# A change to a kernel

A Trainium2 kernel in raw Bass. Each change is traced through the code before it is run; then its result is given, and at the end why.

## The inputs

From the reference program:

~~~python
kernel_name = 'mk_decoder_postln_d1_seqx_r4_f1f54d'
~~~

The reference program's inputs, by name, type and shape:

~~~text
x: float32 [2, 512, 1024]
ctx_4096: float32 [2, 1024, 1024]
L0_attn_qkv_w: float32 [12288, 1024]
L0_attn_out_w: float32 [1024, 4096]
L0_attn_gate_w: float32 [4096, 1024]
L0_attn_norm_w: float32 [4096]
L0_xattn_x1_scale: float32 [1]
L0_xattn_x1_zp: float32 [1]
L0_xattn_x2_scale: float32 [1]
L0_xattn_x2_zp: float32 [1]
L0_ffn_up: float32 [16, 64, 256]
L0_ffn_down: float32 [16, 256, 64]
L0_ffn_perm: int32 [1024]
~~~

## The kernel

This version passes the check below. Parts that the changes do not touch are left out, as marked.

~~~python
import concourse.bass as bass
from concourse import mybir
from contextlib import ExitStack
F32 = mybir.dt.float32
F16 = mybir.dt.float16
BF16 = mybir.dt.bfloat16
I32 = mybir.dt.int32
ALU = mybir.AluOpType
ACT = mybir.ActivationFunctionType
P = 128
B, S, D = 2, 512, 1024
KT = D // P
# ... lines 13 to 15 left out
NG = H // GH
HT = S // 2
CTX = 1024
FH, FD, FM = 16, 64, 256
FP = FH * FD // P
HALF = 512
W_SCALE = 64.0
G_SCALE = 1.0 / 16.0
EPS = 1e-5
Q_MAX = 255.0
Q_MID = 128.0
ROUND = 1.5 * 2.0 ** 23
# ... lines 28 to 34 stand in the diff
UNITS = (0, 1, 2, 3)
LATE_BLOCKS = (5, 1)
CTX_BLOCKS = (0, 4, 2, 6)
AHEAD = 2
LAG = 3
BEHIND = 3
STAGGER = (1, 1)
SCORE_GROUPS = ((0,), (1, 3), (2,))
S_OFF = {0: 0, 1: S, 3: 2 * S - P, 2: 2 * S}
N_SCORES = sum(S - P * j for j in range(ST))
SEMAPHORES = (
    ["const_in", "ones_set", "quant_set", "x_hi", "x_lo", "w_hi", "w_lo", "sig", "silu", "qkv_hi", "qkv_lo",
# ... lines 47 to 53 stand in the diff
    + [f"raw_in{i}" for i in range(NSTAGE)] + [f"raw_out{i}" for i in range(NSTAGE)]
    + [f"decay_in{i}" for i in range(2)]
    + [f"gathered{b}_{p}" for b in range(B) for p in range(FP)]
)
HELD = ("held", 0)
class Ring:
    def __init__(self, slots, free_at):
        self.slots, self.free_at, self.at = list(slots), free_at, 0
    def take(self):
        assert any(self.free_at[slot] is not HELD for slot in self.slots)
        while self.free_at[self.slots[self.at]] is HELD:
            self.at = (self.at + 1) % len(self.slots)
        slot, self.at = self.slots[self.at], (self.at + 1) % len(self.slots)
        token, self.free_at[slot] = self.free_at[slot], HELD
        return slot, slot, token
# ... lines 69 to 72 left out
class Plan:
    def __init__(self):
        self.steps, self.value = [], {}
        self.bank_free = [None] * 8
        self.ring, self.main_ring, self.aring = (Ring(r, self.bank_free) for r in (range(3), range(3, 7), range(7, 8)))
# ... lines 78 to 83 left out
        self.t_mm, self.t_seeded, self.t_p7, self.t_u3, self.t_c22, self.s7_free = {}, None, None, None, None, None
# ... lines 85 to 91 left out
        self.ssq_done, self.acc_done = ("ones_set", 1), {}
        self.ctx_done, self.stash = [None, None], None
        self.row_done, self.row_free = [None, None], None
        self.q1n_free, self.q1t_free = {}, {}
        self.x2_stored, self.x2_over = [[], []], [None, None]
# ... lines 97 to 103 stand in the diff
        return name, self.value[name]
    def add(self, kind, **fields):
        fields["kind"] = kind
        self.steps.append(fields)
        return fields
    def load(self, b, s):
        i, slot, free = self.raw.take()
        self.add("load", b=b, s=s, slot=slot, free=free)
        return i, self.tick(f"raw_in{slot}", 16)
    def load_ffn_weights(self, free):
        for name in ("up", "down"):
            self.add("ffn_load", name=name, free=free)
            self.ffn_w = self.tick("ffn_in", 16)
    def stash_scale(self):
        item = self.stash = self.unsplit.pop(0)
        self.add("stash_scale", slot=item["slot"], landed=item["landed"])
        item["scaled"] = self.tick("ctx_scaled")
    def stash_round(self):
        item = self.stash
        _, b, i = item["what"]
        clamped = self.tick("ctx_clamped")
        self.add("stash_round", b=b, i=i, slot=item["slot"], scaled=item["scaled"], clamped=clamped,
                 done=self.tick("stashed"))
# ... lines 127 to 131 left out
    def load_pair(self, what):
# ... lines 133 to 136 left out
        self.unsplit.append(dict(what=what, slot=slot, landed=landed))
    def split_pair(self, part):
        item = self.unsplit[0]
        wp = self.pairs_split % 2
        if part == 0:
            item["ready"] = {}
            item["s1"], item["s2"], item["s4"] = (self.tick("pair_sum") for _ in range(3))
# ... lines 144 to 152 left out
        if len(item["ready"]) == 7:
            self.pair_slot_free[item["slot"]] = self.tmp_free = lo
            self.pairs_split += 1
            self.unsplit.pop(0)
    def split_vo(self, part):
# ... lines 158 to 166 left out
        if part == 1:
            self.pair_slot_free[item["slot"]] = lo
            self.unsplit.pop(0)
    def product(self, i, b=None):
        wps = [self.pairs % 2] if b is None else [self.pairs % 2, 1 - self.pairs % 2]
        block, x, bank = PRODUCTS[i]
        free = {1: self.bank_free[0], 7: self.bank_free[2], 2: self.t_seeded, 6: self.t_seeded, 5: self.t_u3,
                4: self.t_u3, 3: self.t_c22}[i]
# ... lines 175 to 177 left out
        mm = self.t_mm[i] = self.tick("prod_mm")
# ... lines 179 to 183 left out
    def seed(self):
        self.add("seed", mm=self.t_mm[1], free=self.bank_free[1])
        self.t_seeded = self.tick("seeded")
    def copy_p7(self):
        self.add("copy_p7", mm=self.t_mm[7], free=self.s7_free)
        self.t_p7 = self.tick("p7_copied")
    def add_u3(self):
        self.add("u3", mm=self.t_mm[6], p7=self.t_p7)
        self.t_u3 = self.tick("u3")
    def add_c22(self):
        self.add("c22", mm=self.t_mm[5])
        self.t_c22 = self.tick("c22")
    def result(self, r):
        place, sign = ((0, 1.0), (1, 1.0), (2, -1.0), (None, -1.0))[r]
        return self.t_c22 if r == 3 else self.t_mm[(2, 3, 4)[r]], place, sign
    def release(self, place, token):
        if place is None:
            self.s7_free = token
        else:
            self.bank_free[place] = token
    def gate_out(self, r):
        done, place, sign = self.result(r)
        self.add("gate_out", r=r, done=done, place=place, sign=sign, free=self.gate_free[r // 2])
        self.gate_done[r // 2] = self.tick("gate_sig")
        self.release(place, self.gate_done[r // 2])
    def silu(self, done, place, sign, dst, dst_free):
        gi = self.sig_at % 2
        self.sig_at += 1
        st = self.add("silu", done=done, place=place, sign=sign, gi=gi, sig_free=self.sig_free[gi], sig=self.tick("sig"),
                      silu=self.tick("silu"), dst=dst, free=dst_free if isinstance(dst_free, list) else [dst_free],
# ... lines 214 to 216 left out
    def qk_out(self, which, r):
        done, place, sign = self.result(r)
# ... lines 219 to 222 left out
    def kv_out(self, b, r):
        done, place, sign = self.result(r)
# ... lines 225 to 231 left out
    def v_out(self, r):
        done, place, sign = self.result(r)
# ... lines 234 to 242 left out
        (_, bank0, free0), (_, bank1, free1) = self.main_ring.take(), self.main_ring.take()
        return dict(b=b, banks=(bank0, bank1), free=(free0, free1), mm=[None, None])
    def part_v(self, v, part):
# ... lines 246 to 248 left out
        before = (v["free"][0], v["free"][1], v.get("copied"), v.get("sub"))[part]
        mm = self.tick("v_mm")
# ... lines 251 to 262 left out
    def end_v(self, v, half):
        bank = v["banks"][half]
        done = self.silu(v["mm"][half], bank, 1.0, ("v", v["b"], half), self.v_hl_free[v["b"]])
# ... lines 266 to 277 left out
        st = self.add("scores", h=h, b=b, qk=max(self.qk_done[(name, unit // 2, b)] for name in ("q", "k")),
                      s_free=self.s_free, decay=self.decay_ready[h % 2], parts=[])
        for _ in SCORE_GROUPS:
# ... lines 281 to 288 left out
    def attend(self, n, unit):
        h, b = n * GH + unit // 2, unit % 2
        i, bank, free = self.aring.take()
        gi = self.sig_at % 2
        self.sig_at += 1
        st = self.add("attend", h=h, b=b, bank=bank, free=free, s=self.s_ready, v=self.v_done[b][h % GH], gi=gi,
                      mm=self.tick("attend_mm"), sq_free=self.sig_free[gi], sq=self.tick("sq"),
# ... lines 296 to 303 left out
    def out(self, n, b, s, half):
        i, bank, free = self.main_ring.take()
        st = self.add("out", n=n, b=b, s=s, half=half, bank=bank, free=free, w=self.vo_ready[1] if n < NG - 1 else self.late_ready,
                      gated=max(self.g_done[(i, b)] for i in range(GH)), mm=self.tick("out_mm"),
                      before=self.acc_done.get((b, s, half)))
# ... lines 309 to 320 left out
    def context_row(self, b):
        st = self.add("context_row", b=b, ready=self.ctx_done[b], row_free=self.row_free, parts=[])
        for _ in range(2):
            i, bank, free = self.ring.take()
            part = dict(bank=bank, free=free, mm=self.tick("row_mm"))
            self.row_done[b] = self.tick("row")
            self.ring.give(i, self.row_done[b])
            st["parts"].append(part)
# ... lines 329 to 332 left out
        st = self.add("normalise", b=b, s=s, rstd=("rstd", self.steps_rstd(b, s)), shift=self.tick("shift"))
# ... lines 334 to 336 left out
    def rows_tile(self, b, s):
        i, bank, free = self.ring.take()
        st = self.add("row_scale", b=b, s=s, bank=bank, free=free, ssq=self.ssq_done, mm=self.tick("norm_mm"),
                      var=self.tick("norm_var"))
        rs = self.tick("norm_rstd")
        self.ring.give(i, st["var"])
        j, landed = self.load(b, s)
        yield
        st = self.add("residual", b=b, s=s, slot=j, rs=rs, landed=landed, acc=self.acc_done[(b, s, 1)])
        done = self.tick("resid")
        self.raw.give(j, done)
        for x1 in self.norm(s, b, done):
            yield
        j, slot, free = self.raw.take()
        st = self.add("quantise", b=b, s=s, slot=slot, free=free, x=x1, scaled=self.tick("q1_scaled"),
                      clamped=self.tick("q1_clamped"), dst_free=self.q1n_free[(b, s % 2)])
# ... lines 353 to 355 left out
        i, bank, free = self.ring.take()
        st = self.add("q1_transpose", b=b, s=s, bank=bank, free=free, q1n=q1n, mm=self.tick("q1_tmm"),
                      dst_free=self.q1t_free[(b, s % 2)])
        self.q1n_free[(b, s % 2)] = st["mm"]
        q1t = self.tick("q1_t")
        self.ring.give(i, q1t)
# ... lines 362 to 364 left out
        i, bank, free = self.ring.take()
        st = self.add("row_sum", b=b, s=s, bank=bank, free=free, q1t=q1t, ctx=self.ctx_done[b],
                      mm=self.tick("rsum_mm"), rsum=self.tick("rsum"), row=self.row_done[b])
        self.ring.give(i, st["rsum"])
        rowed = self.tick("rowed")
        st = self.add("ctx_product", b=b, s=s, rowed=rowed, parts=[])
        for _ in range(2):
            i, bank, free = self.ring.take()
            part = dict(bank=bank, free=free, mm=self.tick("x_mm"))
            done = self.tick("x_acc")
            self.ring.give(i, done)
            st["parts"].append(part)
        self.q1t_free[(b, s % 2)] = part["mm"]
        for x2 in self.norm(s, b, done):
            yield
        j, slot, free = self.raw.take()
        st = self.add("x2_store", b=b, s=s, slot=slot, free=free, x2=x2, parts=[])
        for _ in range(2):
            i, bank, bfree = self.ring.take()
            part = dict(bank=bank, free=bfree, mm=self.tick("t_mm"), copy=self.tick("t_copy"))
            self.ring.give(i, part["copy"])
            st["parts"].append(part)
        stored = self.tick(f"raw_out{slot}", 16)
        self.raw.give(j, stored)
        self.x2_stored[b].append(stored)
        self.x2_over[b] = part["mm"]
    def rows_phase(self, b):
        tiles, at = [self.rows_tile(b, s) for s in range(ST)], 0
        while tiles:
            for s, tile in enumerate(list(tiles)):
# ... lines 395 to 400 left out
                yield
            at += 1
            if self.row_done[b] is None and at > 3:
                self.context_row(b)
# ... lines 405 to 411 stand in the diff
            yield
        def up_half(p, mc):
            two = [self.ring.take() for _ in range(2)]
            st = self.add("up", b=b, p=p, mc=mc, banks=[t[1] for t in two], free=[t[2] for t in two], x=got[p],
                          w=self.ffn_w, mm=[self.tick("up_mm") for _ in range(2)], slots=[], h_free=[])
            for a in range(2):
                slot = self.h_at % NH
                self.h_at += 1
                st["slots"].append(slot)
                st["h_free"].append(self.h_free[slot])
                gelu = self.tick("gelu")
                self.ring.give(two[a][0], gelu)
                self.h_free[slot] = HELD
                hs[(p, a, mc)] = (slot, gelu)
        def down_half(p, mc):
            if mc == 0:
                ys[p] = self.ring.take()
            i, bank, free = ys[p]
            st = self.add("down", b=b, p=p, mc=mc, bank=bank, free=free, slots=[], h=[])
            for a in range(2):
                slot, gelu = hs.pop((p, a, mc))
                st["slots"].append(slot)
                st["h"].append(gelu)
                st["mm"] = self.h_free[slot] = self.tick("down_mm")
            if mc == 1:
# ... lines 437 to 479 stand in the diff
                      mean=self.tick("mean"), mean2=self.tick("mean2"), var=self.tick("var"), var_c=self.tick("var_c"),
                      inv=self.tick("inv"))
        rs = self.tick("rs")
        self.ring.give(totals[0][0], st["mean"])
        self.ring.give(totals[1][0], st["inv"])
        yield
        for p in range(FP + BEHIND):
            if p < FP:
                self.add("last_shift", b=b, p=p, mean=st["mean"])
# ... lines 489 to 494 left out
def main_part(plan):
# ... lines 496 to 505 left out
    def load_next():
        if items:
            plan.load_pair(items.pop())
# ... lines 509 to 560 left out
    def product_pair(kind, n, slots, order=(1, 7, 2, 6, 5, 4, 3), b=None):
# ... lines 562 to 588 left out
    for n in range(NG):
        first, last, stashing = n == 0, n == NG - 1, 0 < n <= B * KT // 2
# ... lines 591 to 618 left out
        }, (1, 2, 7, 6, 5, 4, 3) if first else (1, 7, 2, 6, 5, 4, 3))
# ... lines 620 to 625 left out
        } if first else {
# ... lines 627 to 633 left out
        } if last else {
# ... lines 635 to 640 left out
        }, (1, 2, 6, 7, 5, 4, 3) if not first else (1, 7, 2, 6, 5, 4, 3))
        if not first:
            plan.load_decay(n * GH)
            plan.load_decay(n * GH + 1)
        if last:
# ... lines 646 to 650 left out
        } if first else {
# ... lines 652 to 656 left out
        if not first:
# ... lines 658 to 664 left out
    plan.late_slot = 1 - plan.unsplit[0]["slot"]
    plan.late_units_free = plan.pair_slot_free[plan.late_slot]
    product_pair("kv", n, {"p7": out(6, 7), "p3": out(8, 9)}, (1, 2, 6, 7, 5, 4, 3), 0)
    plan.first_mm = dict(plan.t_mm)
    plan.load_ctx(0, {x: plan.first_mm[i] for i, (_, x, _) in PRODUCTS.items()})
# ... lines 670 to 676 left out
def final_part(plan):
    n = NG - 1
    products_over = plan.t_mm[3]
    for slot in range(NSTAGE):
        plan.raw.free_at[slot] = plan.tmp_free if slot == 4 else plan.pair_slot_free[slot // 2]
# ... lines 682 to 686 left out
    def run(*phases, until):
        done = set()
        while not until(done):
            for phase, steps in phases:
                for _ in range(steps):
                    if phase not in done and not until(done):
                        try:
                            next(phase)
                        except StopIteration:
                            done.add(phase)
    def some(phase, steps):
        for _ in range(steps):
            next(phase, None)
    plan.load_ctx(1, {x: plan.t_mm[i] for i, (_, x, _) in PRODUCTS.items()})
    plan.load_ffn_weights(products_over)
    rows = [plan.rows_phase(b) for b in range(B)]
    plan.q1n_free = {(0, i): max(plan.gate_free) for i in range(GH)}
# ... lines 704 to 711 left out
    plan.row_free = plan.qk_free
    plan.q1t_free = {(b, i): plan.qk_free for b in range(B) for i in range(2)}
    some(rows[0], 4)
    plan.attend(n, 3)
    plan.q1n_free.update({(1, i): max(plan.gate_free) for i in range(GH)})
    for j in range(8, 16):
        some(rows[0], 1)
        out(n, j)
    plan.ring.join(plan.main_ring)
# ... lines 721 to 727 stand in the diff
    some(rows[1], 4)
    for _ in range(FP):
        next(ffn[0])
        next(rows[1])
    run((rows[1], 2), (ffn[0], 1), until=lambda done: rows[1] in done)
    plan.sum_free[1] = [plan.q1n_free[(0, 0)], plan.q1n_free[(0, 1)]]
    some(ffn[0], 3)
    some(ffn[1], FP)
    run((ffn[0], 1), until=lambda done: plan.all_up[0])
    run((ffn[0], 1), (ffn[1], 1), until=lambda done: ffn[0] in done)
    run((ffn[1], 1), until=lambda done: ffn[1] in done)
def make_plan():
    plan = Plan()
# ... lines 741 to 743 left out
class Chip:
    def __init__(self, nc, stack, dram):
# ... lines 746 to 748 left out
        self.sem = {n: stack.enter_context(nc.semaphore(n)) for n in SEMAPHORES}
# ... lines 750 to 758 left out
        self.s7 = sb("p7_copy", [P, S], F32)
# ... lines 760 to 762 left out
        self.decay_sb = [sb(f"decay_sb{i}", [P, S], F32) for i in range(2)]
# ... lines 764 to 767 left out
        self.ones32 = sb("ones32", [P, P], F32)
# ... lines 769 to 775 left out
        self.x2p = [a[:, :, :].rearrange("p t d -> p (t d)").rearrange("p (k s) -> p k s", k=KT) for a in self.acc]
# ... lines 777 to 779 left out
        self.ctx_block = [[half[b][i].bitcast(BF16) for i in CTX_BLOCKS] for b in range(B)]
        self.ctx_q = [[self.ctx_block[b][k // 2][:, k % 2 * 4:k % 2 * 4 + 4] for k in range(KT)] for b in range(B)]
        ffn = self.wp[:, :, :, :, :].rearrange("p w n c m -> p (w n c m)").bitcast(F32)
        self.up_sb, self.down_sb = (ffn[:, i * 2 * D:(i + 1) * 2 * D] for i in range(2))
        self.vo_late = [half[0][i] for i in LATE_BLOCKS]
# ... lines 785 to 791 stand in the diff
        self.t2_32 = k_flat.bitcast(F32)
        self.ctx_row = [self.t1_32[:, b * D:(b + 1) * D] for b in range(B)]
        self.q1_t = [[k_flat[:, i * D:(i + 1) * D].bitcast(BF16).rearrange("p (k s) -> p k s", k=KT)
                      for i in (2 * b, 2 * b + 1)] for b in range(B)]
        self.q1_n = [[self.gates[:, i, b].bitcast(BF16) for i in range(2)] for b in range(B)]
        self.sums = ([t[:, :] for t in self.sig32], [self.gates[:, i, 0] for i in range(2)])
# ... lines 798 to 803 left out
        self.banks = [stack.enter_context(nc.psum_tensor(f"bank{i}", [P, HALF], F32)) for i in range(8)]
# ... lines 805 to 841 left out
    def x_source(self, block):
        first, last = slice(0, QT), slice(QT, KT)
        return {0: (self.x2p[0][:, first, :], 1.0, "xm_in0", 16), 1: (self.x2p[0][:, last, :], 1.0, "xm_in3", 16),
                2: (self.t1_32, 1.0, "x_t1", 1), 3: (self.x2p[1][:, last, :], 1.0, "xm_in2", 16),
                4: (self.t2_32, -1.0, "x_t2", 1), 5: (self.x2p[1][:, first, :], 1.0, "x_t3", 1),
                6: (self.x2p[0][:, last, :], 1.0, "x_t4", 1)}[block]
    def placed(self, place):
        return self.s7[:, :] if place is None else self.banks[place][:, :]
    def split_targets(self, st):
        dst = st["dst"]
        if dst[0] == "kv":
            _, b, r = dst
# ... lines 854 to 856 left out
        return [(slice(0, S), self.split_target(dst))]
    def split_target(self, dst):
        if dst[0] == "v":
            return [self.v_hl[:, dst[2], n, dst[1]].rearrange("p i g d -> p (i g d)") for n in range(2)]
        if dst[0] == "v_unit":
            return [self.v_units[dst[1]][:, n * S:(n + 1) * S] for n in range(2)]
        name, r = dst
# ... lines 864 to 870 left out
def like(ap, dst):
    return ap if len(dst.shape) == 2 else ap.rearrange("p (b s) -> p b s", b=B)
def until(engine, sem, token):
    if token is not None:
        engine.wait_ge(sem[token[0]], token[1])
def sync_program(sp, c, plan):
    sem = c.sem
    for st in plan.steps:
        kind = st["kind"]
        if kind == "load":
            until(sp, sem, st["free"])
            sp.dma_start(c.raw[st["slot"]][:, :], c.dram["x_n"][st["b"], st["s"]]).then_inc(sem[f"raw_in{st['slot']}"], 16)
        elif kind == "ffn_load":
            until(sp, sem, st["free"])
            sp.dma_start({"up": c.up_sb, "down": c.down_sb}[st["name"]], c.dram[st["name"]]).then_inc(sem["ffn_in"], 16)
        elif kind == "decay":
            slot = st["h"] % 2
            until(sp, sem, st["free"])
            sp.dma_start(c.decay_sb[slot][:, :], c.dram["decay"][st["h"]]).then_inc(sem[f"decay_in{slot}"], 16)
        elif kind == "pair_load":
            slot = st["slot"]
            until(sp, sem, st["free"])
# ... lines 893 to 897 left out
            until(sp, sem, st["free"])
# ... lines 899 to 903 left out
            until(sp, sem, st["free"])
# ... lines 905 to 908 left out
        elif kind == "stash_round":
            sp.wait_ge(sem["stashed"], st["done"][1])
# ... lines 911 to 914 left out
            until(sp, sem, st["free"])
# ... lines 916 to 923 left out
def three(pe, out, pairs):
    n = 3 * len(pairs)
    m = 0
    for (a_hi, a_lo), (b_hi, b_lo) in pairs:
        for a, b in ((a_hi, b_hi), (a_hi, b_lo), (a_lo, b_hi)):
            m += 1
            last = pe.matmul(out, a, b, start=m == 1, stop=m == n)
    return last
def tensor_program(pe, c, plan):
    sem = c.sem
    for st in plan.steps:
        kind = st["kind"]
# ... lines 936 to 944 left out
            until(pe, sem, st["free"])
# ... lines 946 to 958 left out
        elif kind == "v_part":
            part = st["part"]
            bank, first, ks = c.banks[st["bank"]], part < 2, part // 2 * QT
            w = c.vo[:, :, :].rearrange("p n (k m) -> p n k m", k=KT)
            until(pe, sem, st["before"])
            until(pe, sem, st["x"])
            pe.wait_ge(sem["w_lo"], st["w"][1])
            for i in range(2):
                cols, out = slice((2 * b + i) * P, (2 * b + i + 1) * P), bank[:, i * GH * HD:(i + 1) * GH * HD]
                plain = first and i == 0
# ... lines 969 to 979 left out
                until(pe, sem, part["free"])
# ... lines 981 to 988 left out
            until(pe, sem, st["free"])
# ... lines 990 to 1002 left out
            until(pe, sem, st["free"])
# ... lines 1004 to 1014 left out
                until(pe, sem, part["free"])
# ... lines 1016 to 1018 left out
        elif kind == "row_scale":
            cols = slice(st["s"] * P, (st["s"] + 1) * P)
            until(pe, sem, st["free"])
            pe.wait_ge(sem["ssq"], st["ssq"][1])
            pe.matmul(c.banks[st["bank"]][:, 0:1], c.ssq[:, b, cols], c.ones32[:, 0:1], start=True,
# ... lines 1024 to 1026 left out
            until(pe, sem, st["free"])
# ... lines 1028 to 1032 left out
        elif kind == "row_sum":
            bank, qt = c.banks[st["bank"]], c.q1_t[b][st["s"] % 2]
            until(pe, sem, st["free"])
            pe.wait_ge(sem["q1_t"], st["q1t"][1])
# ... lines 1037 to 1039 left out
            mm.then_inc(sem["rsum_mm"])
        elif kind == "ctx_product":
            qt = c.q1_t[b][st["s"] % 2]
            for half, part in enumerate(st["parts"]):
                bank = c.banks[part["bank"]]
                until(pe, sem, part["free"])
                for k in range(KT):
                    mm = pe.matmul(bank[:, :], qt[:, k, :], c.ctx_q[b][k][:, 2 * half:2 * half + 2], start=k == 0, stop=k == KT - 1)
                mm.then_inc(sem["x_mm"])
        elif kind == "x2_store":
            x = c.acc[b][:, st["s"], :]
            pe.wait_ge(sem["normed"], st["x2"][1])
            for half, part in enumerate(st["parts"]):
                bank = c.banks[part["bank"]]
                until(pe, sem, part["free"])
# ... lines 1055 to 1057 left out
                mm.then_inc(sem["t_mm"])
        elif kind == "up":
            pe.wait_ge(sem[st["x"][0]], st["x"][1])
            pe.wait_ge(sem["ffn_in"], st["w"][1])
            for a in range(2):
                rows, at = slice(a * FD, (a + 1) * FD), st["p"] * FM + st["mc"] * P
                until(pe, sem, st["free"][a])
                pe.matmul(c.banks[st["banks"][a]][:, :], c.up_sb[rows, at:at + P], c.x2p[b][rows, st["p"], :], start=True,
                          stop=True).then_inc(sem["up_mm"])
        elif kind == "down":
            p, mc, bank = st["p"], st["mc"], c.banks[st["bank"]]
            until(pe, sem, st["free"])
            for a in range(2):
                at = ((2 * p + a) * 2 + mc) * FD
                pe.wait_ge(sem["gelu"], st["h"][a][1])
# ... lines 1073 to 1091 stand in the diff
                     (c.quant_sb, "quant")):
        act.dma_start(dst[:, :], d[src]).then_inc(sem["const_in"], 16)
    for st in plan.steps:
        kind = st["kind"]
        b = st.get("b")
        if kind == "pair_split":
            src, (hi, _) = c.pair_blocks(st["part"], st["slot"], st["wp"])
            until(act, sem, st["free"])
            act.wait_ge(sem[st["ready"][0]], st["ready"][1])
            act.activation(hi, src, ACT.Copy, scale=W_SCALE).then_inc(sem["w_hi"])
        elif kind == "vo_split":
            src, (hi, _) = c.vo_part(st["part"], st["slot"], st["late"])
# ... lines 1104 to 1115 left out
            until(act, sem, st["free"])
            act.activation(c.banks[1][:, :], c.banks[0][:, :], ACT.Copy).then_inc(sem["seeded"])
        elif kind == "copy_p7":
            act.wait_ge(sem["prod_mm"], st["mm"][1])
            until(act, sem, st["free"])
            act.activation(c.s7[:, :], c.banks[2][:, :], ACT.Copy).then_inc(sem["p7_copied"])
        elif kind == "gate_out":
            r = st["r"]
            act.wait_ge(sem[st["done"][0]], st["done"][1])
            until(act, sem, st["free"])
            dst = c.gates[:, r // 2, :, r % 2 * HT:(r % 2 + 1) * HT]
            act.activation(dst, like(c.placed(st["place"]), dst), ACT.Sigmoid,
# ... lines 1128 to 1130 left out
            until(act, sem, st["free"])
            act.activation(c.sig32[st["gi"]][:, :], c.banks[st["bank"]][:, :], ACT.Copy).then_inc(sem["v_copied"])
        elif kind == "silu":
            src = c.placed(st["place"])
            act.wait_ge(sem[st["done"][0]], st["done"][1])
# ... lines 1136 to 1140 left out
            for cols, (dst, _) in c.split_targets(st):
                hi = act.activation(dst, like(src[:, cols], dst), ACT.Copy)
# ... lines 1143 to 1150 left out
        elif kind == "attend":
            bank = c.banks[st["bank"]]
            act.wait_ge(sem["attend_mm"], st["mm"][1])
            until(act, sem, st["sq_free"])
            act.activation(c.sig32[st["gi"]][:, :], bank[:, :], ACT.Square).then_inc(sem["sq"])
# ... lines 1156 to 1158 left out
        elif kind == "stash_scale":
            src, _ = c.stash_of(st["slot"])
# ... lines 1161 to 1170 left out
            until(act, sem, st["free"])
            act.activation(c.raw[st["slot"]][:, :], c.acc[b][:, st["s"], :], ACT.Identity, bias=c.z1,
                           scale=c.inv1).then_inc(sem["q1_scaled"])
        elif kind == "q1_transpose":
            act.wait_ge(sem["q1_tmm"], st["mm"][1])
            until(act, sem, st["dst_free"])
            act.activation(c.q1_t[b][st["s"] % 2][:, :, :].rearrange("p k s -> p (k s)"),
                           c.banks[st["bank"]][:, :].bitcast(BF16), ACT.Copy).then_inc(sem["q1_t"])
        elif kind == "x2_store":
            raw = c.raw[st["slot"]]
            for half, part in enumerate(st["parts"]):
                act.wait_ge(sem["t_mm"], part["mm"][1])
                until(act, sem, st["free"])
                act.activation(raw[:, half * HALF:(half + 1) * HALF], c.banks[part["bank"]][:, :],
                               ACT.Copy).then_inc(sem["t_copy"])
            act.wait_ge(sem["t_copy"], part["copy"][1])
            cols = slice(st["s"] * P, (st["s"] + 1) * P)
            act.dma_start(d["scratch"][b].rearrange("(k p) s -> p k s", p=P)[:, :, cols],
                          raw[:, :].rearrange("p (k s) -> p k s", k=KT)).then_inc(sem[f"raw_out{st['slot']}"], 16)
        elif kind == "up":
            for a in range(2):
# ... lines 1192 to 1205 stand in the diff
            act.activation(mean, c.banks[st["banks"][0]][:, :], ACT.Copy, scale=1.0 / D).then_inc(sem["mean"])
            act.wait_ge(sem["mean"], st["mean"][1])
            act.activation(rstd, mean, ACT.Square).then_inc(sem["mean2"])
            act.wait_ge(sem["inv"], st["inv"][1])
            act.activation(rstd, rstd, ACT.Sqrt).then_inc(sem["rs"])
def vector_program(dve, c, plan):
    sem = c.sem
    dve.memset(c.ones32[:, :], 1.0)
# ... lines 1214 to 1216 left out
    def split_low(src, scale, hi, lo):
        return dve.scalar_tensor_tensor(out=lo, in0=src, scalar=scale, in1=hi, op0=ALU.mult, op1=ALU.subtract)
    for st in plan.steps:
        kind = st["kind"]
# ... lines 1221 to 1229 left out
        elif kind == "x_t1":
            dve.wait_ge(sem["xm_in0"], 16)
            dve.wait_ge(sem["xm_in1"], 16)
            dve.tensor_tensor(c.t1_32.rearrange("p (k s) -> p k s", k=QT), c.x2p[0][:, 0:QT, :], c.x2p[1][:, 0:QT, :],
                              ALU.subtract).then_inc(sem["x_t1"])
        elif kind == "x_t3":
            t3 = c.x2p[1][:, 0:QT, :]
            dve.wait_ge(sem["xm_in2"], 16)
            dve.wait_ge(sem["x_t1"], 1)
            dve.tensor_tensor(t3, c.x2p[1][:, QT:KT, :], t3, ALU.subtract).then_inc(sem["x_t3"])
        elif kind == "x_t2":
            dve.wait_ge(sem["x_t1"], 1)
            dve.wait_ge(sem["xm_in2"], 16)
            dve.tensor_tensor(c.t2_32.rearrange("p (k s) -> p k s", k=QT), c.t1_32.rearrange("p (k s) -> p k s", k=QT),
                              c.x2p[1][:, QT:KT, :], ALU.add).then_inc(sem["x_t2"])
        elif kind == "x_t4":
            t4 = c.x2p[0][:, QT:KT, :]
# ... lines 1247 to 1249 left out
        elif kind == "x_split":
            src, sign, _, _ = c.x_source(st["block"])
# ... lines 1252 to 1255 left out
        elif kind == "u3":
# ... lines 1257 to 1259 left out
            dve.tensor_tensor(bank[:, :], c.banks[1][:, :], c.s7[:, :], ALU.add).then_inc(sem["u3"])
        elif kind == "c22":
            dve.wait_ge(sem["prod_mm"], st["mm"][1])
            dve.tensor_tensor(c.s7[:, :], c.banks[1][:, :], c.s7[:, :], ALU.add).then_inc(sem["c22"])
# ... lines 1264 to 1268 left out
        elif kind == "silu":
            src = c.placed(st["place"])
            dve.wait_ge(sem["sig"], st["sig"][1])
            dve.scalar_tensor_tensor(out=src, in0=src, scalar=st["sign"] / W_SCALE, in1=c.sig32[st["gi"]][:, :],
                                     op0=ALU.mult, op1=ALU.mult).then_inc(sem["silu"])
# ... lines 1274 to 1277 left out
        elif kind == "out":
            bank, dst = c.banks[st["bank"]], c.acc[b][:, st["s"], st["half"] * HALF:(st["half"] + 1) * HALF]
            dve.wait_ge(sem["out_mm"], st["mm"][1])
            if st["n"] == 0:
                dve.tensor_copy(dst, bank[:, :]).then_inc(sem["acc"])
            else:
                dve.wait_ge(sem["acc"], st["before"][1])
                dve.tensor_tensor(dst, dst, bank[:, :], ALU.add).then_inc(sem["acc"])
        elif kind == "stash_round":
            src, dst = c.stash_of(st["slot"])
# ... lines 1288 to 1290 left out
            dve.tensor_scalar(dst, src, -(ROUND + Q_MID), None, ALU.add).then_inc(sem["stashed"])
        elif kind == "quant_consts":
# ... lines 1293 to 1296 left out
            dve.tensor_scalar(c.c1, c.z1, -1.0, Q_MID, ALU.mult, ALU.add)
            dve.tensor_scalar(c.c2, c.z2, -1.0, Q_MID, ALU.mult, ALU.add)
            dve.tensor_tensor(c.s12, c.s1, c.s2, ALU.mult).then_inc(sem["norm_eps"])
            dve.wait_ge(sem["norm_eps"], 1)
            dve.tensor_tensor(c.c1s, c.c1, c.s12, ALU.mult)
            dve.tensor_tensor(c.c2s, c.c2, c.s12, ALU.mult).then_inc(sem["norm_eps"])
            dve.wait_ge(sem["norm_eps"], 2)
            dve.tensor_tensor(c.kc, c.c1s, c.c2, ALU.mult).then_inc(sem["norm_eps"])
            dve.wait_ge(sem["norm_eps"], 3)
            dve.tensor_scalar(c.kc, c.kc, float(CTX), None, ALU.mult).then_inc(sem["quant_set"])
            dve.wait_ge(sem["quant_set"], 1)
        elif kind == "scores":
            slot = st["h"] % 2
            dve.wait_ge(sem[f"decay_in{slot}"], st["decay"][1])
            for turn in range(len(SCORE_GROUPS) + 1):
                if turn < len(SCORE_GROUPS):
                    part, width = st["parts"][turn], 0
                    dve.wait_ge(sem["score_mm"], part["mm"][1])
                    for j in SCORE_GROUPS[turn]:
                        n = S - P * j
                        ps = c.banks[part["bank"]][:, width:width + n]
                        ins = dve.tensor_tensor(ps, ps, c.decay_sb[slot][:, 0:n], ALU.mult)
# ... lines 1319 to 1326 left out
        elif kind == "attend":
            h, bank = st["h"], c.banks[st["bank"]]
            dve.wait_ge(sem["sq"], st["sq"][1])
# ... lines 1330 to 1332 left out
            dve.scalar_tensor_tensor(out=bank[:, :], in0=bank[:, :], scalar=c.nw_sb[:, h:h + 1],
                                     in1=c.gate_at(st), op0=ALU.mult, op1=ALU.mult).then_inc(sem["gated"])
# ... lines 1335 to 1337 left out
        elif kind == "context_row":
            for half, part in enumerate(st["parts"]):
                dve.wait_ge(sem["row_mm"], part["mm"][1])
                until(dve, sem, st["row_free"])
                dve.tensor_scalar(c.ctx_row[b][:, half * HALF:(half + 1) * HALF], c.banks[part["bank"]][:, :], c.c1s, c.kc,
                                  ALU.mult, ALU.add).then_inc(sem["row"])
        elif kind == "row_scale":
            power = (G_SCALE * W_SCALE) ** 2
            dve.wait_ge(sem["norm_mm"], st["mm"][1])
            dve.tensor_scalar(c.small_of(st)[:, 4:5], c.banks[st["bank"]][:, 0:1], power / (H * HD), power * EPS,
                              ALU.mult, ALU.add).then_inc(sem["norm_var"])
        elif kind == "residual":
# ... lines 1350 to 1353 left out
            dve.scalar_tensor_tensor(out=x, in0=x, scalar=c.small_of(st)[:, 5:6], in1=c.raw[st["slot"]][:, :],
                                     op0=ALU.mult, op1=ALU.add).then_inc(sem["resid"])
# ... lines 1356 to 1362 left out
        elif kind == "normalise":
            sm = c.small_of(st)
            dve.wait_ge(sem["rstd"], st["rstd"][1])
            dve.tensor_scalar(sm[:, 7:8], sm[:, 0:1], sm[:, 3:4], -1.0, ALU.mult, ALU.mult).then_inc(sem["shift"])
# ... lines 1367 to 1374 left out
        elif kind == "row_sum":
            x, sm = c.acc[b][:, st["s"], :], c.small_of(st)
            dve.wait_ge(sem["rsum_mm"], st["mm"][1])
            dve.tensor_scalar(sm[:, 6:7], c.banks[st["bank"]][:, 0:1], c.c2s, None, ALU.mult).then_inc(sem["rsum"])
            dve.wait_ge(sem["rsum"], st["rsum"][1])
            dve.wait_ge(sem["row"], st["row"][1])
            dve.scalar_tensor_tensor(out=x, in0=x, scalar=sm[:, 6:7], in1=c.ctx_row[b][:, :], op0=ALU.add,
                                     op1=ALU.add).then_inc(sem["rowed"])
        elif kind == "ctx_product":
            for half, part in enumerate(st["parts"]):
                x = c.acc[b][:, st["s"], half * HALF:(half + 1) * HALF]
                dve.wait_ge(sem["x_mm"], part["mm"][1])
                dve.wait_ge(sem["rowed"], st["rowed"][1])
                dve.scalar_tensor_tensor(out=x, in0=c.banks[part["bank"]][:, :], scalar=c.s12, in1=x, op0=ALU.mult,
                                         op1=ALU.add).then_inc(sem["x_acc"])
        elif kind == "down":
            if st["mc"] == 1:
# ... lines 1392 to 1397 stand in the diff
            dve.wait_ge(sem["total_mm"], st["sum2"][1])
            dve.scalar_tensor_tensor(out=var, in0=var, scalar=1.0 / D, in1=rstd, op0=ALU.mult,
                                     op1=ALU.subtract).then_inc(sem["var"])
            dve.wait_ge(sem["var"], st["var"][1])
            dve.tensor_scalar(var, var, 0.0, EPS, ALU.max, ALU.add).then_inc(sem["var_c"])
            dve.wait_ge(sem["var_c"], st["var_c"][1])
            dve.reciprocal(rstd, var).then_inc(sem["inv"])
        elif kind == "last_shift":
            if b == 1:
                y = c.x2p[b][:, st["p"], :]
                dve.wait_ge(sem["mean"], st["mean"][1])
                dve.tensor_tensor(y, y, c.sums[b][0], ALU.subtract).then_inc(sem["y_sub"])
        elif kind == "last_scale":
            y = c.x2p[b][:, st["p"], :]
            dve.wait_ge(sem[st["y"][0]], st["y"][1])
            dve.wait_ge(sem["rs"], st["rs"][1])
            dve.tensor_tensor(y, y, c.sums[b][1], ALU.mult).then_inc(sem["y_mul"])
def gpsimd_program(pool, c, plan):
    sem, d = c.sem, c.dram
    for st in plan.steps:
        kind = st["kind"]
# ... lines 1419 to 1422 left out
            until(pool, sem, st["free"])
# ... lines 1424 to 1430 left out
        elif kind == "attend":
            pool.wait_ge(sem["sq"], st["sq"][1])
            pool.wait_ge(sem[st["ssq_before"][0]], st["ssq_before"][1])
            pool.tensor_tensor(c.ssq[:, b], c.ssq[:, b], c.sig32[st["gi"]][:, :], ALU.add).then_inc(sem["ssq"])
        elif kind == "row_scale":
            sm = c.small_of(st)
            pool.wait_ge(sem["norm_var"], st["var"][1])
# ... lines 1438 to 1444 left out
        elif kind == "gather":
            p = st["p"]
            for token in st["stored"]:
                pool.wait_ge(sem[token[0]], token[1])
            pool.wait_ge(sem["const_in"], 64)
            pool.wait_ge(sem["t_mm"], st["over"][1])
# ... lines 1451 to 1470 stand in the diff
                pool.wait_ge(sem["mean"], st["mean"][1])
                pool.tensor_tensor(y, y, c.sums[b][0], ALU.subtract).then_inc(sem["y_pool"])
        elif kind == "last_scale":
            p = st["p"]
            pool.wait_ge(sem["y_mul"], st["mul"][1])
            pool.indirect_dma_start(d["out"][b], bass.IndirectOffsetOnAxis(ap=c.perm_sb[:, p:p + 1], axis=0),
                                    c.x2p[b][:, p, :], None).then_inc(sem["stored"], 16)
    pool.wait_ge(sem["stored"], 16 * B * FP)
def decoder_program(nc, dram):
    plan = make_plan()
# ... lines 1481 to 1487 left out
def kernel(x, ctx_4096, L0_attn_qkv_w, L0_attn_out_w, L0_attn_gate_w, L0_attn_norm_w, L0_xattn_x1_scale,
# ... lines 1489 to 1500 left out
    data = {
# ... lines 1502 to 1514 left out
        "up": rows(np.asarray(L0_ffn_up).reshape(FP, 2, FD, FM).transpose(1, 2, 0, 3).reshape(P, FP * FM)),
# ... lines 1516 to 1526 left out
~~~

## The check

Each version is built for the chip and then run in the instruction-level simulator with its race detector on. The run must end, and the outputs must be finite and agree with the reference within bounds. A version can fail by a data race, a semaphore race, a deadlock, NaN or inf, wrong values, a read of memory that it has not written, or a refusal by the build. The simulator fills memory that was never written with NaN and refuses most reads of bytes that still belong to an earlier tile.

## Change 1, to the kernel above

~~~diff
--- before.py
+++ after.py
@@ -28,7 +28,6 @@
 LAYER_IDX, N_LAYERS = 1, 32
 NSTAGE = 5
 NH = 8
-POOL_SUMS = (0, 2, 4)
 QT = KT // 2
 BLK = QT * P
 PRODUCTS = {1: (0, 0, 0), 2: (1, 1, 0), 3: (6, 3, 1), 4: (3, 6, 2), 5: (2, 2, 1), 6: (4, 4, 1), 7: (5, 5, 2)}
@@ -47,7 +46,7 @@
      "gate_sig", "score_mm", "decayed", "s_hi", "s_lo", "attend_mm", "sq", "gated", "g_hi", "g_lo", "ssq", "out_mm",
      "acc", "ctx_scaled", "ctx_clamped", "row_mm", "row", "norm_mm", "norm_var", "norm_eps", "norm_rstd",
      "resid", "stats", "aggr", "var_eps", "rstd", "shift", "normed", "q1_scaled", "q1_clamped", "q1_n", "q1_tmm",
-     "q1_t", "rsum_mm", "rsum", "rowed", "x_mm", "x_acc", "t_mm", "t_copy", "ffn_in", "up_mm", "gelu", "down_mm", "y", "sum_act", "sum1", "sq_pool", "sum2", "sq_last", "total_mm", "mean", "mean2", "var", "var_c",
+     "q1_t", "rsum_mm", "rsum", "rowed", "x_mm", "x_acc", "t_mm", "t_copy", "ffn_in", "up_mm", "gelu", "down_mm", "y", "sum_act", "sum1", "sum2", "sq_last", "total_mm", "mean", "mean2", "var", "var_c",
      "inv", "rs", "y_sub", "y_pool", "y_mul", "stored", "bits_set", "x_t1", "x_t3", "x_t2", "x_t4", "pair_sum",
      "prod_mm", "seeded", "p7_copied", "u3", "c22", "v_mm", "v_copied", "v_sub"]
     + ["stashed", "stash_out"] + [f"ctx_in{b}" for b in range(B)] + [f"pair_in{i}" for i in range(2)] + [f"v_turned{r}" for r in range(GH * 2)] + [f"v_late{b}" for b in range(B)] + [f"xm_in{i}" for i in range(4)]
@@ -97,7 +96,6 @@
         self.h_free, self.h_at = [None] * NH, 0
         self.sum_free = [[None, None], [None, None]]
         self.sq_last_free = [None, None]
-        self.sqf_free = None
         self.all_up = [False, False]
     def tick(self, name, by=1):
         self.value[name] = self.value.get(name, 0) + by
@@ -405,7 +403,7 @@
                 yield
     def ffn_phase(self, b):
         got, hs, ys, t_y = {}, {}, {}, {}
-        to_sum, to_total, totals, done = [], [], [], []
+        to_sum, to_add, begun, totals, done = [], [], [], [], []
         for p in range(FP):
             self.add("gather", b=b, p=p, stored=list(self.x2_stored[b]), over=self.x2_over[b])
             got[p] = self.tick(f"gathered{b}_{p}", 16)
@@ -437,43 +435,40 @@
                 y = self.tick("y")
                 self.ring.give(i, y)
                 to_sum.append((p, y))
+        def square():
+            if to_sum:
+                p, y = to_sum.pop(0)
+                i = p % 2
+                self.add("square", b=b, p=p, i=i, y=y, free=self.sum_free[b][1] if p == 0 else self.sq_last_free[i])
+                to_add.append((p, i, y, self.tick("sum_act" if p == 0 else "sq_last")))
         def add_sums():
-            if not to_sum:
-                return
-            p, y = to_sum.pop(0)
-            free = self.sum_free[b]
-            if p == POOL_SUMS[0]:
-                self.add("sums_first", b=b, p=p, y=y, free1=free[0], free2=free[1])
-                free[:] = self.tick("sum1"), self.tick("sum_act")
-            elif p in POOL_SUMS:
-                self.add("sums", b=b, p=p, y=y, sq_free=self.sqf_free, sq=self.tick("sq_pool"), free1=free[0], free2=free[1])
-                free[:] = self.tick("sum1"), self.tick("sum2")
-                self.sqf_free = free[1]
-            else:
-                i = p % 2 if p < FP - 1 else 0
-                self.add("square", b=b, p=p, i=i, y=y, free=self.sq_last_free[i])
-                to_total.append((i, p, y, self.tick("sq_last")))
+            if to_add and to_add[0][0] < FP - b:
+                p, i, y, sq = to_add.pop(0)
+                if p == 0:
+                    begun.append(sq)
+                else:
+                    self.add("sums", b=b, p=p, i=i, y=y, free=self.sum_free[b][0], sq=sq,
+                             before=begun[0] if p == 1 else self.sum_free[b][1])
+                    self.sum_free[b] = [self.tick("sum1"), self.tick("sum2")]
+                    self.sq_last_free[i] = self.sum_free[b][1]
         def total():
-            if not to_total:
-                return
-            i, p, y, sq = to_total.pop(0)
-            first, last = not totals, p == FP - 1
-            if first:
-                totals.extend(self.ring.take() for _ in range(2))
-            self.add("total", b=b, p=p, i=i, y=y, sq=sq, first=first, last=last, banks=[t[1] for t in totals],
-                     free=[t[2] for t in totals] if first else [None, None], sums=list(self.sum_free[b]))
+            totals.extend(self.ring.take() for _ in range(2))
+            st = self.add("total", b=b, banks=[t[1] for t in totals], free=[t[2] for t in totals], sums=list(self.sum_free[b]),
+                          last=to_add.pop(0) if to_add else None)
             done[:] = self.tick("total_mm"), self.tick("total_mm")
-            self.sq_last_free[i] = done[1]
+            if st["last"]:
+                self.sq_last_free[st["last"][1]] = done[1]
         for n in range(2 * FP + LAG):
             if n < 2 * FP:
                 up_half(n // 2, n % 2)
                 yield
             self.all_up[b] = n >= 2 * FP
-            add_sums()
+            square()
             if n >= LAG:
                 down_half((n - LAG) // 2, (n - LAG) % 2)
-                total()
+                add_sums()
                 yield
+        square()
         add_sums()
         total()
         st = self.add("last_stats", b=b, banks=[t[1] for t in totals], sum1=done[0], sum2=done[1],
@@ -721,7 +716,6 @@
     plan.ring.join(plan.aring)
     plan.sum_free[0] = list(plan.sig_free)
     plan.sq_last_free[:] = plan.decay_free
-    plan.sqf_free = plan.s7_free
     plan.h_free[:] = [max(plan.v_hl_free)] * 4 + [plan.g_free[0]] * 2 + [plan.g_free[1]] * 2
     run((rows[0], 3), (rows[1], 1), until=lambda done: rows[0] in done)
     ffn = [plan.ffn_phase(b) for b in range(B)]
@@ -785,7 +779,6 @@
         raw_flat = self.raw_pair[:, :, :, :].rearrange("p w c m -> p (w c m)")
         self.raw = [raw_flat[:, i * D:(i + 1) * D] for i in range(4)]
         self.raw.append(self.sums_pair[:, 0:2].rearrange("p c m -> p (c m)"))
-        self.sq32 = self.s7
         q_flat = self.units["q"][:, :, :, :, :].rearrange("p h n b s -> p (h n b s)")
         k_flat = self.units["k"][:, :, :, :, :].rearrange("p h n b s -> p (h n b s)")
         self.t1_32 = q_flat.bitcast(F32)
@@ -1073,19 +1066,23 @@
                 pe.matmul(bank[a * FD:(a + 1) * FD, :], c.down_sb[:, at:at + FD], c.hid[st["slots"][a]], start=mc == 0,
                           stop=mc == 1).then_inc(sem["down_mm"])
         elif kind == "total":
-            y, sq, first = c.x2p[b][:, st["p"], :], c.decay_sb[st["i"]][:, :], st["first"]
             tot1, tot2 = (c.banks[i][:, :] for i in st["banks"])
+            last = st["last"]
             until(pe, sem, st["free"][0])
+            until(pe, sem, st["sums"][0])
+            mm = pe.matmul(tot1, c.ones32[:, :], c.sums[b][0], start=True, stop=not last)
+            if last:
+                p, i, y, sq = last
+                pe.wait_ge(sem["y"], y[1])
+                mm = pe.matmul(tot1, c.ones32[:, :], c.x2p[b][:, p, :], start=False, stop=True)
+            mm.then_inc(sem["total_mm"])
             until(pe, sem, st["free"][1])
-            if st["last"]:
-                until(pe, sem, st["sums"][0])
-                pe.matmul(tot1, c.ones32[:, :], c.sums[b][0], start=first, stop=False)
-                until(pe, sem, st["sums"][1])
-                pe.matmul(tot2, c.ones32[:, :], c.sums[b][1], start=first, stop=False)
-            pe.wait_ge(sem["y"], st["y"][1])
-            pe.matmul(tot1, c.ones32[:, :], y, start=first and not st["last"], stop=st["last"]).then_inc(sem["total_mm"])
-            pe.wait_ge(sem["sq_last"], st["sq"][1])
-            pe.matmul(tot2, c.ones32[:, :], sq, start=first and not st["last"], stop=st["last"]).then_inc(sem["total_mm"])
+            until(pe, sem, st["sums"][1])
+            mm = pe.matmul(tot2, c.ones32[:, :], c.sums[b][1], start=True, stop=not last)
+            if last:
+                pe.wait_ge(sem["sq_last"], sq[1])
+                mm = pe.matmul(tot2, c.ones32[:, :], c.decay_sb[i][:, :], start=False, stop=True)
+            mm.then_inc(sem["total_mm"])
 def scalar_program(act, c, plan):
     sem, d = c.sem, c.dram
     for dst, src in ((c.nw_sb, "norm_w"), (c.ident32, "ident"), (c.perm_sb, "perm"),
@@ -1192,14 +1189,11 @@
                 act.wait_ge(sem["up_mm"], st["mm"][a][1])
                 until(act, sem, st["h_free"][a])
                 act.activation(c.hid[st["slots"][a]], c.banks[st["banks"][a]][:, :], ACT.Gelu).then_inc(sem["gelu"])
-        elif kind == "sums_first":
-            act.wait_ge(sem["y"], st["y"][1])
-            until(act, sem, st["free2"])
-            act.activation(c.sums[b][1], c.x2p[b][:, st["p"], :], ACT.Square).then_inc(sem["sum_act"])
         elif kind == "square":
+            dst = c.sums[b][1] if st["p"] == 0 else c.decay_sb[st["i"]][:, :]
             act.wait_ge(sem["y"], st["y"][1])
             until(act, sem, st["free"])
-            act.activation(c.decay_sb[st["i"]][:, :], c.x2p[b][:, st["p"], :], ACT.Square).then_inc(sem["sq_last"])
+            act.activation(dst, c.x2p[b][:, st["p"], :], ACT.Square).then_inc(sem["sum_act" if st["p"] == 0 else "sq_last"])
         elif kind == "last_stats":
             mean, rstd = c.sums[b][0], c.sums[b][1]
             act.wait_ge(sem["total_mm"], st["sum1"][1])
@@ -1392,6 +1386,15 @@
                 y = c.x2p[b][:, st["p"], :]
                 dve.wait_ge(sem["down_mm"], st["mm"][1])
                 dve.tensor_tensor(y, c.banks[st["bank"]][:, :], y, ALU.add).then_inc(sem["y"])
+        elif kind == "sums":
+            p, (sum1, sum2) = st["p"], c.sums[b]
+            y = c.x2p[b]
+            dve.wait_ge(sem["y"], st["y"][1])
+            until(dve, sem, st["free"])
+            dve.tensor_tensor(sum1, y[:, 0, :] if p == 1 else sum1, y[:, p, :], ALU.add).then_inc(sem["sum1"])
+            dve.wait_ge(sem["sq_last"], st["sq"][1])
+            until(dve, sem, st["before"])
+            dve.tensor_tensor(sum2, sum2, c.decay_sb[st["i"]][:, :], ALU.add).then_inc(sem["sum2"])
         elif kind == "last_stats":
             var, rstd = c.banks[st["banks"][1]][:, :], c.sums[b][1]
             dve.wait_ge(sem["mean2"], st["mean2"][1])
@@ -1451,20 +1454,6 @@
             pool.indirect_dma_start(c.x2p[b][:, p, :], None, d["scratch"][b],
                                     bass.IndirectOffsetOnAxis(ap=c.perm_sb[:, p:p + 1], axis=0)
                                     ).then_inc(sem[f"gathered{b}_{p}"], 16)
-        elif kind == "sums_first":
-            pool.wait_ge(sem["y"], st["y"][1])
-            until(pool, sem, st["free1"])
-            pool.tensor_copy(c.sums[b][0], c.x2p[b][:, st["p"], :]).then_inc(sem["sum1"])
-        elif kind == "sums":
-            y, (sum1, sum2) = c.x2p[b][:, st["p"], :], c.sums[b]
-            pool.wait_ge(sem["y"], st["y"][1])
-            until(pool, sem, st["sq_free"])
-            pool.tensor_tensor(c.sq32[:, :], y, y, ALU.mult).then_inc(sem["sq_pool"])
-            until(pool, sem, st["free1"])
-            pool.tensor_tensor(sum1, sum1, y, ALU.add).then_inc(sem["sum1"])
-            pool.wait_ge(sem["sq_pool"], st["sq"][1])
-            until(pool, sem, st["free2"])
-            pool.tensor_tensor(sum2, sum2, c.sq32[:, :], ALU.add).then_inc(sem["sum2"])
         elif kind == "last_shift":
             if b == 0:
                 y = c.x2p[b][:, st["p"], :]
~~~

### Trace

1. Hunks in order.
- `POOL_SUMS` is deleted.
- Semaphore `sq_pool` is deleted.
- `sqf_free` is deleted from the plan, here and in `final_part`.
- `ffn_phase` lists become `to_sum, to_add, begun, totals, done`.
- New `square()`, rewritten `add_sums()` and `total()`. They touch `sums[b][0]`, `sums[b][1]`, `decay_sb[p % 2]`, and semaphores `sum_act`, `sq_last`, `sum1`, `sum2`, `total_mm`. Two ring banks are now taken once at the end.
- `self.sq32` alias is deleted.
- PE `total`: one matmul per bank, plus one more per bank when `last` is set. The order of waits and increments changes.
- ACT: `sums_first` is deleted, and `square` picks its destination.
- DVE: new `sums` branch with two adds.
- Pool: `sums_first` and `sums` are deleted.

2. Loop trips, FP = 16*64//128 = 8 and LAG = 3. `down_half(0, 1)` comes at n = 4 and appends p = 0 to `to_sum`. At n = 5 `square()` plans p = 0 into `sums[b][1]` with token `sum_act`, and `add_sums` in the same trip only puts it in `begun`. p = 1 is appended at n = 6; at n = 7 it is squared into `decay_sb[1]`, and a `sums` step follows. p = 6 is appended at n = 16 and handled at n = 17. p = 7 is appended at n = 18, the last trip, and is squared after the loop. With b = 0, 7 < 8 gives a `sums` step and `last` None. With b = 1, 7 < 7 is false, so `total` pops p = 7 as `last`. All eight tiles are counted once on each batch.

3. Can the two phases collide on `decay_sb[i]` through the shared `sq_last_free`? A collision needs a yield between `square()` and the step that renews the token. For n >= LAG the trip runs `square()`, `down_half`, `add_sums()`, then `yield`. After the loop `square()`, `add_sums()`, `total()` run without a yield. So `self.sq_last_free[i] = self.sum_free[b][1]`, or `done[1]` for the last tile, is in place before the other phase plans a square. No collision arises.

4. DVE `sums`, p = 1: `sum1 = y[:, 0] + y[:, 1]`. The wait on `y` for p = 1 lies above the count of p = 0, and both increments come from DVE, a strict FIFO queue by the Trainium skill's PSUM page. `free` is the initial `sum_free[b][0]`, the release of `sig32[0]` for b = 0 and of the first `q1_n` slot for b = 1. The second add waits for `sq_last`, then for `before` = the `sum_act` token, so the ACT-written first square is there. For p = 2 and later `free` is the previous `sum1` and `before` the previous `sum2`, which supplies the same-engine waits. Operands are fp32 [128, 512] in SBUF with equal start partitions; the forms are legal for DVE.

5. Semaphore ownership: `sum1` and `sum2` are now raised by DVE only, `sum_act` and `sq_last` by ACT only, each in plan order. The removed `sq_pool` has no printed user left. Could the waits form a cycle? A `sums` waits for its square, which waits for an earlier `down` and an earlier `sums`; `total` waits for planned earlier steps. Every wait points backwards in the plan, so none forms.

6. PE `total`, b = 0. `last` is None, so the sequence is: wait `sums[0]` (`sum1`), `mm = pe.matmul(tot1, c.ones32[:, :], c.sums[b][0], start=True, stop=not last)`, `mm.then_inc(sem["total_mm"])`, giving count 1 (`done[0]`). Only then `until(pe, sem, st["sums"][1])` and the matmul into `tot2` that reads `c.sums[b][1]`, giving count 2 (`done[1]`). Flags are sound: each bank has its own start and stop.

7. The consumer, ACT `last_stats`: `mean, rstd = c.sums[b][0], c.sums[b][1]`, then `act.wait_ge(sem["total_mm"], st["sum1"][1])`, where `sum1=done[0]`, count 1. ACT writes `mean` into `sums[b][0]`; its PE reader has finished by count 1, so that write is ordered. Next it waits for its own `mean` and runs `act.activation(rstd, mean, ACT.Square)`, which writes `sums[b][1]`.

8. What orders that write after PE's read of `sums[b][1]` into `tot2`? The read is the matmul behind count 2. ACT has waited for count 1 only. The printed ACT lines between these two activations contain just the wait on `mean`, and `inv` is waited for only before the Sqrt. DVE does wait for `sum2` = `done[1]` before it uses `var`, but that orders DVE, not the ACT Square. No line closes the question.

9. How did the earlier version order it? The removed lines issued both matmuls on `c.sums[b][0]` and `c.sums[b][1]` first, and only afterwards the matmul with `y` that raised `total_mm` to the `sum1` value. MATMULs complete in program order by the Trainium skill's TensorE page, so the `sum1` count then implied that `sums[b][1]` had been read. The rewritten order drops this.

10. The writer side is exposed too. For b = 0 the last DVE `sum1` add releases PE and then ACT, while DVE's last `sum2` add into `sums[b][1]` is still to come, covered by no wait of ACT. ACT's own last `square` precedes `last_stats` in its queue, and that settles nothing about the DVE add, which starts after its `sum1` add. So ACT's Square and DVE's write also stand unordered, besides the PE read.

11. For b = 1 `last` is p = 7: count `done[0]` is raised by the `x2p` matmul, still before `until(pe, sem, st["sums"][1])` and the read of `sums[1][1]`, which is `gates[:, 1, 0]`. The same gap occurs.

12. Remaining places. `last_shift` overwrites `y` after `mean`; `mean` follows the final `sum1`, which for b = 0 follows all DVE reads of `y` (for b = 1 PE also waits for the `y` of p = 7 before it raises `done[0]`), and ACT squares precede `mean` in its FIFO. Banks: `totals` are taken late and released as before by `mean` and `inv`, and the tot1 read by ACT beside the tot2 write by PE is on different banks. Space shrinks or stays.

13. Weighing: the plan and the build look consistent, and no cycle or illegal operand was found. The unordered pair on `sums[b][1]`, ACT Square against the PE matmul read and the DVE `sum2` add, exists on every schedule, since no chain of waits joins them; b = 0 meets it first. A race detector should report it before wrong numbers could matter. The forecast is a data race.

Verdict before the run: it fails with a data race (chance of passing: 4 in 100).

### Result

The version failed with a data race.

~~~text
RaceCondition: Single-core race (core 0)
WRITE(sig32_1) without proper synchronization with prior op WRITE(sig32_1) which is DVE instruction #1770, but this WRITE is only synchronized with DVE instructions through #1769.
Prior Instruction I-20099 : DVE TensorTensor wait:S[sum2]>=6 out=[dt.float32@sig32_1_set:[[512, 128], [1, 512]]] in=[dt.float32@sig32_1_set:[[512, 128], [1, 512]], dt.float32@decay_sb1_set:[[512, 128], [1, 512]]] op=AluOpType.add  update:S[sum2]++1
Current Instruction I-16036 : ACT Activation wait:S[mean]>=1 out=[dt.float32@sig32_1_set:[[512, 128], [1, 512]]] in=[dt.float32@sig32_0_set:[[512, 128], [1, 512]], 0, 1, 0] func=ActivationFunctionType.Square  update:S[mean2]++1
~~~

## Trying a fix

Steps 8 and 10 found it: `sig32_1` is `c.sums[0][1]`; DVE #1770, waiting `sum2`>=6, is the p = 7 add, and ACT's Square is covered only through #1769. ACT needs the second `total_mm` count, which follows both PE's read and that add; waiting there keeps the new PE order.

~~~diff
--- before.py
+++ after.py
@@ -1200,4 +1200,5 @@
             act.activation(mean, c.banks[st["banks"][0]][:, :], ACT.Copy, scale=1.0 / D).then_inc(sem["mean"])
             act.wait_ge(sem["mean"], st["mean"][1])
+            act.wait_ge(sem["total_mm"], st["sum2"][1])
             act.activation(rstd, mean, ACT.Square).then_inc(sem["mean2"])
             act.wait_ge(sem["inv"], st["inv"][1])
~~~

PE waits for the final `sum2`, reads `sums[b][1]`, then raises `total_mm` to `done[1]`; the added wait puts ACT's Square after all three, on both batches. The count is already planned and DVE uses it too. A cycle is the new risk, but PE's `total` needs only steps planned before `last_stats`, not `mean2` or `inv`. A fault hidden behind the first stop remains possible, though the other shared tiles trace as ordered. A pass is expected. Chance of passing: 91 in 100.

The patched version passed the check.

The run confirms that the added `total_mm` wait clears the reported race and exposes no second fault in the simulator; the patched version was not run on a chip. It cures the fault and keeps PE's new order, giving up ACT's Square beside the `tot2` matmuls. For b = 1 it also covers the `decay_sb` matmul. Another place is PE's `total`: raise `done[0]` after `sums[b][1]` is read.

## Why change 1 failed

A count protects only what is ordered before it. In the kernel before the change the same ACT lines were safe: PE waited for both sums and issued both matmuls on them before the one that raised `total_mm` to `done[0]`.

A chip is exposed too: by the Trainium skill's architecture page, unsynchronised access to the same memory is a real hazard, and a late add would corrupt the variance. Whether the timing would ever hit is not run.

The trace in hindsight. The forecast of a data race was right. Steps 7 and 8 decided it by following count `done[0]` from PE into ACT's Square, and step 10 named the very pair reported. Step 13 is too wide: it calls the DVE `sum2` add unordered on `sums[b][1]` for either batch, and that holds for b = 0 alone. Step 8's PE read of `sums[b][1]` is not named by the message, but the same wait closes it. Step 11's gap for b = 1 is that PE read alone: the last add there is p = 6, and DVE's `y` add for p = 7, which PE awaits, comes later in the DVE queue. The patched version has neither gap. No step that carries the verdict leaned on left-out lines.

To carry over. When a change moves a semaphore increment to an earlier instruction, list every buffer that the waiter reads or overwrites after that count, and check that the accesses which must come first are still implied by it or by another wait.
